# A change to a kernel

A Trainium2 kernel in raw Bass. Each change is traced through the code before it is run; then its result is given, and at the end why.

## The inputs

From the reference program:

~~~python
kernel_name = 'mk_macaron_d1_jaxref_r8_ff24c4'
~~~

The reference program's inputs, by name, type and shape:

~~~text
L0_attn_hidden_states: float32 [1, 2048, 256]
L0_attn_in_proj_w: float32 [256, 1344]
L0_attn_conv_w: float32 [768, 4]
L0_attn_conv_b: float32 [768]
L0_attn_A_log: float32 [64]
L0_attn_D: float32 [64]
L0_attn_dt_bias: float32 [64]
L0_attn_norm_w: float32 [512]
L0_attn_out_proj_w: float32 [512, 256]
L0_ffn_lut: float32 [16]
L0_ffn_gate_idx: int32 [688, 256]
L0_ffn_up_idx: int32 [688, 256]
L0_ffn_down_idx: int32 [256, 688]
~~~

## The kernel

This version passes the check below. Parts that the changes do not touch are left out, as marked.

~~~python
from contextlib import ExitStack
import concourse.bass as bass
from concourse import mybir
F32 = mybir.dt.float32
F32R = mybir.dt.float32r
I32 = mybir.dt.int32
ALU = mybir.AluOpType
ACT = mybir.ActivationFunctionType
P = 128
L = 2048
HID = 256
KC = HID // P
TILES = L // P
GT = 4
GROUPS = TILES // GT
GN = GT * P
FF = 688
FCH = 6
FLAST = FF - 5 * P
LUT = 16
INTER = 512
HEADS = 64
PD = INTER // HEADS
NS = 128
KCONV = 4
CONV = INTER + 2 * NS
PROJ = 2 * INTER + 2 * NS + HEADS
PCH = 11
# ... lines 29 to 31 left out
BLOCKS = L // Q
HG = 16
EPS = 1e-5
MUP_Z, MUP_X = 0.25, 0.5
GUC = 11
def split_mm(pe, out, w_hi, w_lo, x_hi, x_lo, start, stop):
# ... lines 38 to 44 stand in the diff
        gu_idx = sb("gu_idx", [P, GUC, HID], I32)
        dn_idx = sb("dn_idx", [P, 2, FF], I32)
        mask = [sb(f"mask{b}", [P, LUT, HID], F32R) for b in range(2)]
        lut = sb("lut_bc", [P, LUT])
        lut_h, lut_l = sb("lut_h", [P, LUT], F32R), sb("lut_l", [P, LUT], F32R)
        diag = sb("diag", [P, LUT, 2, P], F32R)
        win_raw = sb("win_raw", [P, KC, PROJ])
        wout_raw = sb("wout_raw", [P, 4, HID])
        bank = [ctx.enter_context(nc.psum_tensor(f"look{b}", [P, 2, 2, P], F32)) for b in range(2)]
        idx_pad, gate_in, up_in, mix_in, down_in, lut_in, x_in, small_in, win_in, wout_in = map(sem, (
            "idx_pad", "gate_in", "up_in", "mix_in", "down_in", "lut_in", "x_in", "small_in", "win_in", "wout_in"))
        lut_ok, diag_ok, mask_ok, prod_ok, evac_ok, zeroed, split_hi, wout_s, split_lo, ident_ok = map(sem, (
            "lut_ok", "diag_ok", "mask_ok", "prod_ok", "evac_ok", "zeroed", "split_hi", "wout_s", "split_lo",
            "ident_ok"))
# ... lines 59 to 76 stand in the diff
                sp.dma_start(T["conv_b"][:, :], A["conv_b"].rearrange("(k p) -> p k", p=P)).then_inc(small_in, 16)
                sp.dma_start(T["conv_w"][:, :, :], A["conv_w"].rearrange("(k p) j -> p k j", p=P)
                             ).then_inc(small_in, 16)
                for half in range(2):
                    r = slice(HEADS * half, HEADS * half + HEADS)
                    sp.dma_start(T["a_log"][r, :], A["A_log"].unsqueeze(1)).then_inc(small_in, 16)
                    sp.dma_start(T["dt_b"][r, :], A["dt_bias"].unsqueeze(1)).then_inc(small_in, 16)
                for hh in range(HG):
                    sp.dma_start(T["d_ch"][PD * hh:PD * hh + PD, :],
                                 A["D"].rearrange("(g h) -> h g", h=HG)[hh:hh + 1, :].broadcast_to([PD, 4])
                                 ).then_inc(small_in, 16)
            sp.wait_ge(x_in, 16)
            sp.wait_ge(small_in, 16 * (7 + HG))
        @block.gpsimd
        def _(pool):
            pool.memset(T["ident"][:, :], 0.0).then_inc(ident_ok, 1)
            pool.wait_ge(ident_ok, 1)
            pool.affine_select(out=T["ident"][:, :], in_=T["ident"][:, :], compare_op=ALU.not_equal, fill=1.0,
                               base=0, pattern=[[-1, P]], channel_multiplier=1).then_inc(ident_ok, 1)
            pool.memset(gu_idx[:, GUC - 1, :], LUT).then_inc(idx_pad, 1)
            pool.memset(T["ones"][:, :], 1.0)
# ... lines 98 to 103 stand in the diff
                               ALU.subtract)
            pool.tensor_tensor(win[:, 1, :, PCH - 1, HEADS:P], win_raw[:, :, PROJ - HEADS:PROJ],
                               win[:, 0, :, PCH - 1, HEADS:P].bitcast(F32), ALU.subtract)
            pool.wait_ge(split_hi, 3)
            pool.tensor_tensor(wout[:, 1, :, :], wout_raw[:, :, :], wout[:, 0, :, :].bitcast(F32), ALU.subtract)
        @block.vector
        def _(dve):
# ... lines 111 to 116 left out
            for k in range(LUT):
                for hl, part in enumerate((lut_h, lut_l)):
                    dve.tensor_scalar(diag[:, k, hl, :], T["ident"][:, :], part[:, k:k + 1].bitcast(F32), None,
                                      ALU.mult).then_inc(diag_ok, 1)
            def masks(b, src, n, unit):
                dve.wait_ge(prod_ok, unit + 1)
                for k in range(LUT):
# ... lines 124 to 132 stand in the diff
            masks(0, gu_idx[:, GUC - 1, :], HID, GUC - 1)
# ... lines 134 to 148 stand in the diff
                for n, (dst, rows) in enumerate(squares):
# ... lines 150 to 156 stand in the diff
            evac(0, GUC - 1, [(wgu[:, :, kc, GUC - 1, :], P) for kc in range(KC)])
            act.wait_ge(zeroed, 2)
            for n, (m, _, _, fs) in enumerate(DOWN):
                evac((GUC + n) % 2, GUC + n, [(wd[0:rows, :, f, P * m:P * m + P], rows) for f, rows in fs])
            act.wait_ge(wout_in, 16)
            act.wait_ge(small_in, 16 * (7 + HG))
            for k in range(4):
                act.activation(wout_raw[:, k, :], wout_raw[:, k, :], ACT.Copy,
                               scale=T["norm_w"][:, k:k + 1]).then_inc(wout_s, 1)
            act.wait_ge(wout_s, 4)
            act.activation(wout[:, 0, :, :], wout_raw[:, :, :], ACT.Copy).then_inc(split_hi, 1)
        @block.tensor
        def _(pe):
            pe.wait_ge(diag_ok, 2 * LUT)
            def lookup(b, unit):
                pe.wait_ge(evac_ok, unit + 1)
                for n in range(2):
                    for k in range(LUT):
                        if n == 0 and k % 4 == 0:
                            pe.wait_ge(mask_ok, unit * LUT + k + 4)
# ... lines 177 to 190 stand in the diff
        self.mv = sb("mv", [P, GT, 2])
# ... lines 192 to 255 stand in the diff
        gate = [ps(f"gate{b}", [P, GN]) for b in range(2)]
        up = [ps(f"up{b}", [P, GN]) for b in range(2)]
        down = [ps(f"down{b}", [P, 2, HID]) for b in range(2)]
        gate_ok, up_ok, silu_ok, h_ok, h_hi, h_lo = map(sem, ("gate_ok", "up_ok", "silu_ok", "h_ok", "h_hi", "h_lo"))
        down_ok, res_ok, hz, stored = map(sem, ("down_ok", "res_ok", "hz", "stored"))
        wgu, wd, x_res = T["wgu"], T["wd"], T["x_res"]
        xflat = x_res[:, :, :].rearrange("p t c -> p (t c)")
        PAIRS = GT // 2
        block = ctx.enter_context(nc.Block())
        def rows(c):
# ... lines 266 to 276 stand in the diff
                    dve.wait_ge(silu_ok, g * FCH + c + 1)
                    if c < FCH - 1:
                        dve.wait_ge(up_ok, g * (FCH - 1) + c + 1)
                        other = up[c % 2][:, :]
                    else:
                        other = gate[c % 2][64:64 + r, :]
                    dve.tensor_tensor(h[0:r, :], sg[c % 2][0:r, :], other, ALU.mult).then_inc(h_ok, 1)
                    dve.wait_ge(h_hi, g * FCH + c + 1)
                    dve.tensor_tensor(hT[0:r, 1, c, :], h[0:r, :], hT[0:r, 0, c, :].bitcast(F32),
                                      ALU.subtract).then_inc(h_lo, 1)
                    if ahead and c == 0:
                        norm.dve_stats(dve, g + 1)
                    if ahead and c == 2:
                        norm.dve_xn(dve, g + 1)
                    dve.wait_ge(h_lo, g * FCH + c + 1)
                if ahead:
                    norm.dve_lo(dve, g + 1)
                for j in range(PAIRS):
                    dve.wait_ge(down_ok, g * PAIRS + j + 1)
# ... lines 296 to 312 stand in the diff
                    act.wait_ge(gate_ok, g * FCH + c + 1)
                    act.activation(sg[c % 2][0:r, :], gate[c % 2][0:r, :], ACT.Silu).then_inc(silu_ok, 1)
                    act.wait_ge(h_ok, g * FCH + c + 3)
# ... lines 316 to 327 stand in the diff
                    pe.wait_ge(h_ok, g * FCH + c + 1)
                    parts = [(gate[c % 2], c, gate_ok), (up[c % 2], 5 + c, up_ok)] if c < FCH - 1 \
                        else [(gate[c % 2], GUC - 1, gate_ok)]
                    for bank, wc, done in parts:
                        for kc in range(KC):
# ... lines 333 to 354 stand in the diff
                for name in ("wgu", "wd"):
                    chip = T[name][tuple([slice(None)] * len(T[name].shape))].bitcast(F32)
                    sp.dma_start(T[name + "_dram"], chip).then_inc(stored, 16)
                sp.wait_ge(stored, 32)
            else:
                dst = out[0].rearrange("(t p) c -> p t c", p=P)
                for g in range(GROUPS):
# ... lines 362 to 372 stand in the diff
        bank = [ctx.enter_context(nc.psum_tensor(f"pj{b}", [P, GN], F32)) for b in range(4)]
        mm_ok, ev_ok, carry_v, carry_p, tap_v, tap_p = map(sem, ("mm_ok", "ev_ok", "carry_v", "carry_p", "tap_v", "tap_p"))
        w_ok, prod_ok, seen = map(sem, ("w_ok", "prod_ok", "seen"))
        win, cv, zs = T["win"], T["cv"], T["zs"]
        cw, cb = T["conv_w"], T["conv_b"]
        ORDER = (10, 8, 9, 4, 5, 6, 7, 0, 1, 2, 3)
        V_CH, P_CH = (0, 1, 2, 3), (4, 5)
        EV_FREE = 3
        block = ctx.enter_context(nc.Block())
        def evacuated(g, place):
            return g * PCH + (place + 1 + EV_FREE)
        @block.vector
# ... lines 385 to 398 stand in the diff
                    dst = cv[:, c, bass.ds(g * GN, GN)]
                    for k in range(HALO):
                        if k:
                            dve.wait_ge(tap_v, g * (HALO * len(V_CH)) + n)
                        dve.scalar_tensor_tensor(dst, pre[:, c, k:k + GN], cw[:, c, k:k + 1], dst,
                                                 ALU.mult, ALU.add).then_inc(tap_v, 1)
# ... lines 405 to 412 stand in the diff
        @block.gpsimd
# ... lines 414 to 424 stand in the diff
                    after(ev_ok, evacuated(g, ORDER.index(4 + c)))
                    for k in range(HALO):
                        if n or j:
                            after(tap_p, g * (HALO * len(P_CH)) + n)
                        pool.tensor_scalar(prod[:, :], pre[:, c, k:k + GN], cw[:, c, k:k + 1], None,
                                           ALU.mult).then_inc(prod_ok, 1)
                        n += 1
                        after(prod_ok, g * (HALO * len(P_CH)) + n)
# ... lines 433 to 446 stand in the diff
                    src = bank[place % 4][:, :]
                    if c < 4:
                        act.activation(zs[:, c, bass.ds(g * GN, GN)], src, ACT.Silu, scale=MUP_Z).then_inc(ev_ok, 1)
                    elif c < 4 + XCH:
                        x = c - 4
                        if x in V_CH:
                            act.wait_ge(carry_v, g * len(V_CH) + V_CH.index(x) + 1)
                        else:
                            act.wait_ge(carry_p, g * len(P_CH) + P_CH.index(x) + 1)
                        act.activation(pre[:, x, HALO:HALO + GN], src, ACT.Copy)
                        act.activation(cv[:, x, bass.ds(g * GN, GN)], src, ACT.Identity, scale=cw[:, x, HALO:HALO + 1],
                                       bias=cb[:, x:x + 1]).then_inc(ev_ok, 1)
# ... lines 459 to 470 stand in the diff
                    last_user = place - 4 if place >= 4 else PCH - 4 + (place + 1) % 4 - PCH
                    pe.wait_ge(ev_ok, g * PCH + max(last_user + 1 + EV_FREE, 1))
                    for kc in range(KC):
# ... lines 474 to 480 stand in the diff
            over_groups(pe, body)
def build_decay(nc, T):
    with ExitStack() as ctx:
        sb = lambda n, s, d=F32: ctx.enter_context(nc.sbuf_tensor(n, s, d))
        sem = lambda n: ctx.enter_context(nc.semaphore(n))
        H = L // 2
# ... lines 487 to 489 left out
        A = sb("A_neg", [P, 1])
# ... lines 491 to 493 left out
        pt_dt = ctx.enter_context(nc.psum_tensor("pt_dt", [P, HT, 2, HEADS], F32))
        pt_cp = ctx.enter_context(nc.psum_tensor("pt_cp", [P, HT, 2, HEADS], F32))
        pt_d = ctx.enter_context(nc.psum_tensor("pt_d", [HB, P], F32))
        abs_ok, exp_ok, ln_ok, eA_ok, a_ok, u_ok, nd_ok, s_ok, dt_ok, A_ok = map(sem, (
            "abs_ok", "exp_ok", "ln_ok", "eA_ok", "a_ok", "u_ok", "nd_ok", "s_ok", "dt_ok", "A_ok"))
        a0_ok, az_ok, cp_ok, dend_ok, dendT_ok, zero_ok, dma_ok = map(sem, (
            "a0_ok", "az_ok", "cp_ok", "dend_ok", "dendT_ok", "zero_ok", "dma_ok"))
        tr_d, tr_dt, tr_cp = map(sem, ("tr_d", "tr_dt", "tr_cp"))
        halves = [(k, slice(HEADS * k, HEADS * k + HEADS)) for k in range(2)]
        raw = T["dt_raw"]
        block = ctx.enter_context(nc.Block())
        def store_a(eng, k, r):
            eng.wait_ge(az_ok, 1)
            eng.dma_start(T["a_dram"].rearrange("b h i -> h b i")[:, HB * k:HB * k + HB, :],
                          a[r, :].rearrange("h (b i) -> h b i", i=Q)).then_inc(dma_ok, 16)
        @block.vector
        def _(dve):
# ... lines 511 to 515 left out
            dve.tensor_scalar(A[:, :], eA[:, :], -1.0, None, ALU.mult).then_inc(A_ok, 1)
# ... lines 517 to 541 left out
        def _(act):
# ... lines 543 to 551 left out
            act.activation(a[:, :], dt[:, :], ACT.Exp, scale=A[:, 0:1]).then_inc(a_ok, 1)
            store_a(act, *halves[1])
            act.wait_ge(tr_dt, 1)
            act.activation(T["dt_tok"][:, :, :].rearrange("p (k t) h -> p k t h", k=2),
                           pt_dt[:, :, :, :].rearrange("p t k h -> p k t h"), ACT.Copy)
            act.wait_ge(tr_cp, 1)
            for b in range(NB // 2, NB):
                for q in range(4):
                    act.activation(
                        T["cp_g"][Q * q:Q * q + Q, :, b, :].rearrange("p (k t) h -> p k t h", k=2),
                        pt_cp[Q * b:Q * b + Q, :, :, HG * q:HG * q + HG].rearrange("p t k h -> p k t h"), ACT.Copy)
# ... lines 563 to 566 left out
        def _(pe):
            pe.wait_ge(dt_ok, 2)
            for t in range(HT):
                last = pe.transpose(pt_dt[:, t, :, :].rearrange("p k h -> p (k h)"), dt[:, P * t:P * t + P],
                                    T["ident"][:, :])
            last.then_inc(tr_dt, 1)
            pe.wait_ge(cp_ok, 1)
            for t in range(HT):
                last = pe.transpose(pt_cp[:, t, :, :].rearrange("p k h -> p (k h)"), cp[:, P * t:P * t + P],
                                    T["ident"][:, :])
            last.then_inc(tr_cp, 1)
# ... lines 578 to 580 left out
        def _(sp):
            store_a(sp, *halves[0])
            sp.wait_ge(dendT_ok, 1)
            sp.dma_start(T["dend_dram"].rearrange("(k b) h -> b k h", k=2),
                         dendT[:, :].rearrange("b (k h) -> b k h", k=2)).then_inc(dma_ok, 16)
            sp.wait_ge(dma_ok, 48)
def build_scan(nc, T):
    with ExitStack() as ctx:
        sb = lambda n, s, d=F32: ctx.enter_context(nc.sbuf_tensor(n, s, d))
        ps = lambda n, s: ctx.enter_context(nc.psum_tensor(n, s, F32))
        sem = lambda n: ctx.enter_context(nc.semaphore(n))
        HI = HEADS * Q
        d0 = [sb(f"d0_{b}", [P, HI]) for b in range(2)]
        dend = [sb(f"dend_{b}", [P, NB, HEADS]) for b in range(2)]
        eye_q = sb("eye_q", [P, HG * Q])
        lmat = sb("lmat", [P, HEADS, Q])
        mmat = sb("mmat", [P, HEADS, Q])
        xbd = sb("xbd", [P, HEADS, NB, PD])
        xT = [sb(f"xs_{b}", [P, 4, P]) for b in range(4)]
# ... lines 600 to 612 left out
        ytr, outp = ps("ytr", [P, NB, P]), ps("outp", [P, HID])
        names = ("scan_ok", "smul_ok", "xs_ok", "bc_ok", "tr_ok", "gs_ok", "bm_ok", "xdt_ok", "xbd_ok", "xr_ok",
                 "m_ok", "new_ok", "add_ok", "yint_ok", "intra_ok", "yi_ok", "y_ok", "ytr_ok", "yf_ok", "sq_ok",
                 "u_ok", "uhi_ok", "ulo_ok", "red_ok", "ss_ok", "ve_ok", "rs_ok", "out_ok", "res_ok", "set_ok",
                 "eye_ok")
        s = {n: sem("c_" + n) for n in names}
        d0_in = [sem(f"d0_in{b}") for b in range(2)]
        dend_in = [sem(f"dend_in{b}") for b in range(2)]
        loaded = sem("ffn_loaded")
        FREE = dict(scan_ok=2, smul_ok=8, m_ok=2, yint_ok=2, new_ok=4, intra_ok=1, xdt_ok=1, bm_ok=4, gs_ok=1,
                    add_ok=2, y_ok=1, yf_ok=16, res_ok=1, xbd_ok=4, ytr_ok=1, sq_ok=1, uhi_ok=1, ss_ok=1,
                    out_ok=1, u_ok=1, ulo_ok=1, red_ok=1, ve_ok=2)
        PER = dict(smul_ok=4, new_ok=4, bm_ok=4, add_ok=4, xbd_ok=4, yf_ok=4)
        cv, zs, x_res, wout = T["cv"], T["zs"], T["x_res"], T["wout"]
# ... lines 627 to 630 left out
        def count(name, tile, after=0, part=0):
            i, c = tile
            per = PER.get(name, 1)
            base = FREE.get(name, 0) + (part if part else per)
            return times((i, c + after), per) + base
        def wait(eng, name, tile, after=0, part=0):
            value = count(name, tile, after, part)
            if tile[0] is not None or value > 0:
                eng.wait_ge(s[name], value)
# ... lines 640 to 651 left out
        def _(sp):
            with sp.Fori(0, TILES // 4) as i:
                for c in range(4):
                    tile = (i, c)
                    wait(sp, "scan_ok", tile, -2)
                    for b in range(NB):
                        src = T["a_dram"].rearrange("b h i -> b (h i)")[bass.ds(i * 16 + c * 4 + b, 1), :]
                        sp.dma_start(d0[c % 2][Q * b:Q * b + Q, :], src.broadcast_to([Q, HI])).then_inc(d0_in[c % 2], 16)
                    wait(sp, "smul_ok", tile, -2)
                    src = T["dend_dram"].rearrange("(t b) h -> t (b h)", b=NB)[bass.ds(i * 4 + c, 1), :]
                    sp.dma_start(dend[c % 2][:, :, :].rearrange("p b h -> p (b h)"),
                                 src.broadcast_to([P, NB * HEADS])).then_inc(dend_in[c % 2], 16)
            wait(sp, "xs_ok", (None, TILES - 1))
            wait(sp, "bc_ok", (None, TILES - 1))
            for name in ("wgu", "wd"):
                chip = T[name][tuple([slice(None)] * len(T[name].shape))].bitcast(F32)
                sp.dma_start(chip, T[name + "_dram"]).then_inc(loaded, 16)
            sp.wait_ge(loaded, 32)
        @block.scalar
        def _(act):
# ... lines 672 to 677 left out
            def silus(n):
                tok = bass.ds(times(n, P), P)
                wait(act, "yf_ok", n, -4)
                act.activation(xT[n[1] % 4][:, :, :], cv[:, 0:4, tok], ACT.Silu).then_inc(s["xs_ok"], 1)
                wait(act, "yint_ok", n, -4)
                act.activation(bc[n[1] % 4][:, :, :], cv[:, 4:6, tok], ACT.Silu).then_inc(s["bc_ok"], 1)
            def step(c, i, do_a, do_b, do_c):
                a, z = (i, c), (i, c - 2)
                if do_a:
                    wait(act, "tr_ok", a)
                    wait(act, "m_ok", a, -2)
                    act.activation(gs[c % 2][:, :], BG[:, NS:NS + Q], ACT.Copy).then_inc(s["gs_ok"], 1)
                    wait(act, "new_ok", a, -2)
                    for b in range(NB):
                        r = slice(Q * b, Q * b + Q)
                        act.activation(bm[c % 2][r, b, :], BG[r, 0:NS], ACT.Copy).then_inc(s["bm_ok"], 1)
# ... lines 694 to 713 left out
        def _(dve):
# ... lines 715 to 730 left out
            def step(c, i, do_a, do_b, do_c):
                a, b_, z = (i, c), (i, c - 1), (i, c - 2)
                if do_a:
# ... lines 734 to 737 left out
                    dve.tensor_tensor(xdt[:, :].rearrange("p (h d) -> p h d", d=PD),
                                      X[:, :].rearrange("p (h d) -> p h d", d=PD),
                                      dt.unsqueeze(2).broadcast_to([P, HEADS, PD]), ALU.mult).then_inc(s["xdt_ok"], 1)
                if do_c:
# ... lines 742 to 752 left out
                    dve.tensor_tensor(u[:, :].rearrange("p (g t) -> p g t", g=4),
                                      yf[:, :].rearrange("p (g t) -> p g t", g=4),
                                      zs[:, :, bass.ds(times(z, P), P)], ALU.mult).then_inc(s["u_ok"], 1)
# ... lines 756 to 775 left out
                if do_c:
                    wait(dve, "ss_ok", z)
                    dve.tensor_scalar(ve[:, :], BG[:, NS + Q:NS + Q + 1], 1.0 / INTER, EPS, ALU.mult, ALU.add
                                      ).then_inc(s["ve_ok"], 1)
# ... lines 780 to 783 left out
                if do_a:
# ... lines 785 to 787 left out
                    dve.tensor_tensor(xr[:, :].rearrange("p (h d) -> p h d", d=PD),
                                      xdt[:, :].rearrange("p (h d) -> p h d", d=PD),
                                      lmat[:, :, Q - 1:Q].broadcast_to([P, HEADS, PD]), ALU.mult
                                      ).then_inc(s["xr_ok"], 1)
                if do_b:
                    wait(dve, "yint_ok", b_)
                    wait(dve, "ytr_ok", b_, -1)
                    cp = T["cp_g"][:, :, :, :].rearrange("p t b h -> p (t b h)")[:, bass.ds(times(b_, HEADS), HEADS)]
                    dve.tensor_tensor(y[:, :].rearrange("p (h d) -> p h d", d=PD),
                                      yint[:, :, :].rearrange("p b (h d) -> p (b h) d", d=PD),
                                      cp.unsqueeze(2).broadcast_to([P, HEADS, PD]), ALU.mult).then_inc(s["yi_ok"], 1)
# ... lines 799 to 802 left out
                if do_c:
                    wait(dve, "out_ok", z)
                    wait(dve, "rs_ok", z)
                    xt = x_res[:, :, :].rearrange("p t c -> p (t c)")[:, bass.ds(times(z, HID), HID)]
                    dve.scalar_tensor_tensor(xt, outp[:, :], rstd[:, 0:1], xt, ALU.mult, ALU.add
                                             ).then_inc(s["res_ok"], 1)
            pipeline(dve, step)
        @block.gpsimd
        def _(pool):
# ... lines 812 to 818 left out
            for b in range(NB):
                part = eye_q[Q * b:Q * b + Q, :].rearrange("p (h i) -> p h i", i=Q)
                ins = pool.affine_select(out=part, in_=part, compare_op=ALU.not_equal, fill=1.0, base=0,
                                         pattern=[[0, HG], [-1, Q]], channel_multiplier=1)
            ins.then_inc(s["eye_ok"], 1)
            def step(c, i, do_a, do_b, do_c):
                a, b_, z = (i, c), (i, c - 1), (i, c - 2)
                if do_b:
                    pool.wait_ge(dend_in[(c - 1) % 2], half(b_) * 16)
                    for b in range(NB):
                        wait(pool, "add_ok", b_, 0, b) if b else wait(pool, "add_ok", b_, -1)
                        src = s0[(c - 1) % 2][:, :] if b == 0 else s123[:, b - 1, :]
                        pool.tensor_tensor(tmp[:, :].rearrange("p (h d) -> p h d", d=PD),
                                           src.rearrange("p (h d) -> p h d", d=PD),
                                           dend[(c - 1) % 2][:, b, :].unsqueeze(2).broadcast_to([P, HEADS, PD]),
                                           ALU.mult).then_inc(s["smul_ok"], 1)
                if do_c:
                    wait(pool, "ve_ok", z)
                    wait(pool, "res_ok", z, -1)
                    pool.tensor_tensor(rstd[:, :], ve[:, :], T["m_half"][:, 0:1], ALU.pow).then_inc(s["rs_ok"], 1)
                if do_a:
# ... lines 840 to 842 left out
                    pool.tensor_tensor(mmat[:, :, :], lmat[:, :, :],
                                       gs[c % 2][:, :].unsqueeze(1).broadcast_to([P, HEADS, Q]), ALU.mult
# ... lines 845 to 847 left out
        def _(pe):
# ... lines 849 to 861 left out
            def step(c, i, do_a, do_b, do_c):
                a, b_, z = (i, c), (i, c - 1), (i, c - 2)
                if do_a:
                    wait(pe, "xs_ok", a)
                    wait(pe, "xdt_ok", a, -1)
                    for g in range(4):
                        pe.transpose(X[:, P * g:P * g + P], xT[c % 4][:, g, :], T["ident"][:, :])
# ... lines 869 to 871 left out
                    wait(pe, "ve_ok", a, -3)
                    pe.transpose(BG[:, 0:NS], bc[c % 4][:, 0, :], T["ident"][:, :])
                    for b in range(NB):
                        r = slice(Q * b, Q * b + Q)
# ... lines 876 to 910 left out
                if do_c:
                    wait(pe, "ulo_ok", z)
                    wait(pe, "res_ok", z, -1)
                    for k in range(4):
                        ins = split_mm(pe, outp[:, :], uh[:, 0, k, :], uh[:, 1, k, :], wout[:, 0, k, :],
# ... lines 916 to 918 left out
def build(nc, A, out):
    T = {}
    for name, shape, dt in (("a_dram", (BLOCKS, HEADS, Q), F32), ("dend_dram", (BLOCKS, HEADS), F32),
                            ("wgu_dram", (P, 2, KC, GUC, P), F32), ("wd_dram", (P, 2, FCH, HID), F32)):
        T[name] = nc.dram_tensor(name, shape, dt, kind="Internal").ap()
    with ExitStack() as base:
        def put(stack, *tensors, side="left"):
            for name, shape, *dt in tensors:
                T[name] = stack.enter_context(nc.sbuf_tensor(f"{name}_{len(T)}", shape, (dt or [F32])[0], side=side))
        put(base, ("x_res", [P, TILES, HID]), ("wout", [P, 2, 4, HID], F32R), ("ident", [P, P]), ("ones", [P, 1]),
            ("m_half", [P, GT]), ("norm_w", [P, 4]), ("conv_b", [P, XCH]), ("conv_w", [P, XCH, KCONV]),
# ... lines 930 to 954 stand in the diff
            down="L0_ffn_down_idx")
def kernel(**inputs):
    import numpy as _np
    import concourse.bacc as _bacc
    from concourse.bass_utils import run_bass_kernel_spmd as _run
    nc = _bacc.Bacc("TRN2", target_bir_lowering=False, num_devices=1)
    arrays, args = {}, {}
    for short, name in _INS.items():
        a = _np.ascontiguousarray(inputs[name])
        arrays[f"in_{short}"] = a
        args[short] = nc.dram_tensor(f"in_{short}", a.shape, mybir.dt.from_np(a.dtype), kind="ExternalInput").ap()
    out = nc.dram_tensor("out_0", (1, L, HID), F32, kind="ExternalOutput").ap()
    build(nc, args, out)
    return _run(nc, [arrays], core_ids=[0]).results[0]["out_0"]
~~~

## The check

Each version is built for the chip and then run in the instruction-level simulator with its race detector on. The run must end, and the outputs must be finite and agree with the reference within bounds. A version can fail by a data race, a semaphore race, a deadlock, NaN or inf, wrong values, a read of memory that it has not written, or a refusal by the build. The simulator fills memory that was never written with NaN and refuses most reads of bytes that still belong to an earlier tile.

## Change 1, to the kernel above

~~~diff
--- before.py
+++ after.py
@@ -38,7 +38,7 @@
     pe.matmul(out, w_hi, x_hi, start=start, stop=False)
     pe.matmul(out, w_hi, x_lo, start=False, stop=False)
     return pe.matmul(out, w_lo, x_hi, start=False, stop=stop)
-def build_weights(nc, T, A):
+def build_weights(nc, T, A, norm):
     with ExitStack() as ctx:
         sb = lambda n, s, d=F32: ctx.enter_context(nc.sbuf_tensor(n, s, d))
         sem = lambda n: ctx.enter_context(nc.semaphore(n))
@@ -59,18 +59,21 @@
         win, wout, wgu, wd = T["win"], T["wout"], T["wgu"], T["wd"]
         DOWN = [(m, 2 * P * j, min(2 * P, FF - 2 * P * j), [(f, min(P, FF - P * f)) for f in (2 * j, 2 * j + 1)])
                 for m in range(2) for j in range(FCH // 2)]
+        x0_in = sem("x0_in")
+        x_in_dram = A["x"][0].rearrange("(t p) c -> p t c", p=P)
         block = ctx.enter_context(nc.Block())
         @block.sync
         def _(sp):
             sp.dma_start(lut[:, :], A["lut"].unsqueeze(0).broadcast_to([P, LUT])).then_inc(lut_in, 16)
-            sp.dma_start(gu_idx[:, 0:5, :], A["gate"][0:5 * P, :].rearrange("(c p) h -> p c h", p=P)
-                         ).then_inc(gate_in, 16)
+            for c in range(5):
+                sp.dma_start(gu_idx[:, c, :], A["gate"][c * P:c * P + P, :]).then_inc(gate_in, 16)
+            sp.dma_start(T["x_res"][:, 0:GT, :], x_in_dram[:, 0:GT, :]).then_inc(x0_in, 16)
             sp.wait_ge(idx_pad, 1)
             sp.dma_start(gu_idx[0:FLAST, 10, :], A["gate"][5 * P:FF, :]).then_inc(mix_in, 16)
             sp.dma_start(gu_idx[64:64 + FLAST, 10, :], A["up"][5 * P:FF, :]).then_inc(mix_in, 16)
             sp.dma_start(dn_idx[:, :, :], A["down"].rearrange("(c p) f -> p c f", p=P)).then_inc(down_in, 16)
             sp.dma_start(win_raw[:, :, :], A["in_w"].rearrange("(k p) n -> p k n", p=P)).then_inc(win_in, 16)
-            sp.dma_start(T["x_res"][:, :, :], A["x"][0].rearrange("(t p) c -> p t c", p=P)).then_inc(x_in, 16)
+            sp.dma_start(T["x_res"][:, GT:, :], x_in_dram[:, GT:, :]).then_inc(x_in, 16)
             sp.dma_start(wout_raw[:, :, :], A["out_w"].rearrange("(k p) n -> p k n", p=P)).then_inc(wout_in, 16)
             with nc.allow_non_contiguous_dma(reason="per-channel vectors, small"):
                 sp.dma_start(T["norm_w"][:, :], A["norm_w"].rearrange("(k p) -> p k", p=P)).then_inc(small_in, 16)
@@ -98,6 +101,7 @@
             pool.memset(T["m_half"][:, :], -0.5)
             for hl in range(2):
                 pool.memset(wd[:, hl, FCH - 1, :].bitcast(F32), 0.0).then_inc(zeroed, 1)
+            norm.pool_rstd(pool, 0)
             pool.wait_ge(split_hi, 2)
             pool.tensor_tensor(win[:, 1, :, :, :].rearrange("p k c n -> p k (c n)")[:, :, 0:PROJ], win_raw[:, :, :],
                                win[:, 0, :, :, :].rearrange("p k c n -> p k (c n)")[:, :, 0:PROJ].bitcast(F32),
@@ -124,9 +128,16 @@
                     dve.tensor_scalar(mask[b][:, k, 0:n], src, float(k), None, ALU.is_equal).then_inc(mask_ok, 1)
             dve.sem_inc(prod_ok, 2)
             gu = gu_idx[:, :, :].rearrange("p c h -> p (c h)")
-            dve.wait_ge(gate_in, 16)
+            for unit in range(2):
+                dve.wait_ge(gate_in, 16 * 2)
+                masks(unit, gu_idx[:, unit, :], HID, unit)
+            dve.wait_ge(gate_in, 16 * 5)
             dve.wait_ge(up_in, 16)
-            with dve.Fori(0, GUC // 2) as i:
+            dve.wait_ge(x0_in, 16)
+            norm.dve_start(dve)
+            norm.dve_stats(dve, 0)
+            norm.dve_xn(dve, 0)
+            with dve.Fori(1, GUC // 2) as i:
                 for b in range(2):
                     masks(b, gu[:, bass.ds(i * (2 * HID) + b * HID, HID)], HID, i * 2 + b)
             dve.wait_ge(mix_in, 32)
@@ -134,15 +145,17 @@
             dve.wait_ge(down_in, 16)
             for n, (m, f0, cols, _) in enumerate(DOWN):
                 masks((GUC + n) % 2, dn_idx[:, m, f0:f0 + cols], cols, GUC + n)
+            norm.dve_lo(dve, 0)
         @block.scalar
         def _(act):
             act.dma_start(gu_idx[:, 5:10, :], A["up"][0:5 * P, :].rearrange("(c p) h -> p c h", p=P)
                           ).then_inc(up_in, 16)
-            act.wait_ge(win_in, 16)
-            act.activation(win[:, 0, :, :, :].rearrange("p k c n -> p k (c n)")[:, :, 0:PROJ], win_raw[:, :, :],
-                           ACT.Copy).then_inc(split_hi, 1)
-            act.activation(win[:, 0, :, PCH - 1, HEADS:P], win_raw[:, :, PROJ - HEADS:PROJ], ACT.Copy
-                           ).then_inc(split_hi, 1)
+            def win_hi():
+                act.wait_ge(win_in, 16)
+                act.activation(win[:, 0, :, :, :].rearrange("p k c n -> p k (c n)")[:, :, 0:PROJ], win_raw[:, :, :],
+                               ACT.Copy).then_inc(split_hi, 1)
+                act.activation(win[:, 0, :, PCH - 1, HEADS:P], win_raw[:, :, PROJ - HEADS:PROJ], ACT.Copy
+                               ).then_inc(split_hi, 1)
             act.sem_inc(evac_ok, 2)
             def evac(b, unit, squares):
                 act.wait_ge(prod_ok, unit + 3)
@@ -150,7 +163,11 @@
                     ins = act.activation(dst, bank[b][0:rows, n, :, :], ACT.Copy)
                 ins.then_inc(evac_ok, 1)
             gu = wgu[:, :, :, :, :].rearrange("p l k c n -> p l k (c n)")
-            with act.Fori(0, GUC // 2) as i:
+            for unit in range(2):
+                evac(unit, unit, [(wgu[:, :, kc, unit, :], P) for kc in range(KC)])
+            norm.act_hi(act, 0)
+            win_hi()
+            with act.Fori(1, GUC // 2) as i:
                 for b in range(2):
                     cols = bass.ds(i * (2 * P) + b * P, P)
                     evac(b, i * 2 + b, [(gu[:, :, kc, cols], P) for kc in range(KC)])
@@ -177,14 +194,17 @@
                         ins = pe.matmul(bank[b][:, n, :, :], mask[b][:, k, P * n:P * n + P], diag[:, k, :, :],
                                         start=k == 0, stop=k == LUT - 1)
                 ins.then_inc(prod_ok, 1)
-            with pe.Fori(0, GUC // 2) as i:
+            for unit in range(2):
+                lookup(unit, unit)
+            norm.pe_transpose(pe, 0)
+            with pe.Fori(1, GUC // 2) as i:
                 for b in range(2):
                     lookup(b, i * 2 + b)
             for unit in range(GUC - 1, GUC + len(DOWN)):
                 lookup(unit % 2, unit)
 class Norm:
-    def __init__(self, nc, ctx, T, tag):
-        sb = lambda n, s, d=F32: ctx.enter_context(nc.sbuf_tensor(tag + n, s, d))
+    def __init__(self, nc, ctx, T, tag, side="left"):
+        sb = lambda n, s, d=F32: ctx.enter_context(nc.sbuf_tensor(tag + n, s, d, side=side))
         sem = lambda n: ctx.enter_context(nc.semaphore(tag + n))
         self.T = T
         self.stats = sb("stats", [P, GT, 6])
@@ -192,64 +212,68 @@
         self.ve = sb("ve", [P, GT])
         self.rstd = sb("rstd", [P, GT])
         self.xn = sb("xn", [P, GT, HID])
-        self.xT = sb("xT", [P, 2, KC, GN], F32R)
+        self.xT = sb("xT", [P, 2, KC, L], F32R)
+        self.base = 0
         self.pt = [ctx.enter_context(nc.psum_tensor(f"{tag}pt{k}", [P, GN], F32)) for k in range(KC)]
         self.stat_ok, self.mv_ok, self.ve_ok, self.rstd_ok = map(sem, ("stat_ok", "mv_ok", "ve_ok", "rstd_ok"))
         self.xn_ok, self.pt_ok, self.hi_ok, self.lo_ok = map(sem, ("xn_ok", "pt_ok", "hi_ok", "lo_ok"))
         self.stat_seen = sem("stat_seen")
     def rows(self, g, t):
+        g = g % GROUPS if isinstance(g, int) else g
         x = self.T["x_res"][:, :, :].rearrange("p t c -> p (t c)")
         return x[:, bass.ds(g * (GT * HID) + t * HID, HID)]
+    def tokens(self, g):
+        return bass.ds((g % GROUPS if isinstance(g, int) else g) * GN, GN)
     def dve_start(self, dve):
         dve.sem_inc(self.lo_ok, KC)
         dve.sem_inc(self.pt_ok, 1)
     def dve_stats(self, dve, g):
         for t in range(GT):
             dve.bn_stats(self.stats[:, t, :], self.rows(g, t)).then_inc(self.stat_ok, 1)
-        dve.wait_ge(self.stat_ok, g * GT + GT)
+        dve.wait_ge(self.stat_ok, (g + self.base) * GT + GT)
         dve.sem_inc(self.stat_seen, 1)
         for t in range(GT):
             dve.bn_aggr(self.mv[:, t, :], self.stats[:, t, :]).then_inc(self.mv_ok, 1)
-        dve.wait_ge(self.mv_ok, g * GT + GT)
+        dve.wait_ge(self.mv_ok, (g + self.base) * GT + GT)
         dve.tensor_scalar(self.ve[:, :], self.mv[:, :, 1], EPS, None, ALU.add).then_inc(self.ve_ok, 1)
     def pool_rstd(self, pool, g):
-        pool.wait_ge(self.ve_ok, g + 1)
+        pool.wait_ge(self.ve_ok, g + self.base + 1)
         pool.tensor_tensor(self.rstd[:, :], self.ve[:, :], self.T["m_half"][:, 0:GT], ALU.pow).then_inc(self.rstd_ok, 1)
     def dve_xn(self, dve, g):
-        dve.wait_ge(self.rstd_ok, g + 1)
-        dve.wait_ge(self.pt_ok, g + 1)
+        dve.wait_ge(self.rstd_ok, g + self.base + 1)
+        dve.wait_ge(self.pt_ok, g + self.base + 1)
         for t in range(GT):
             dve.tensor_scalar(self.xn[:, t, :], self.rows(g, t), self.mv[:, t, 0:1], self.rstd[:, t:t + 1],
                               ALU.subtract, ALU.mult).then_inc(self.xn_ok, 1)
     def pe_transpose(self, pe, g):
-        pe.wait_ge(self.xn_ok, g * GT + GT)
-        pe.wait_ge(self.lo_ok, g * KC + KC)
+        pe.wait_ge(self.xn_ok, (g + self.base) * GT + GT)
+        pe.wait_ge(self.lo_ok, (g + self.base) * KC + KC)
         for kc in range(KC):
             for t in range(GT):
                 last = pe.transpose(self.pt[kc][:, P * t:P * t + P], self.xn[:, t, P * kc:P * kc + P],
                                     self.T["ident"][:, :])
         last.then_inc(self.pt_ok, 1)
     def act_hi(self, act, g):
-        act.wait_ge(self.pt_ok, g + 2)
+        act.wait_ge(self.pt_ok, g + self.base + 2)
         for kc in range(KC):
-            act.activation(self.xT[:, 0, kc, :], self.pt[kc][:, :], ACT.Copy).then_inc(self.hi_ok, 1)
+            act.activation(self.xT[:, 0, kc, self.tokens(g)], self.pt[kc][:, :], ACT.Copy).then_inc(self.hi_ok, 1)
     def dve_lo(self, dve, g):
         for kc in range(KC):
-            dve.wait_ge(self.hi_ok, g * KC + kc + 1)
-            dve.tensor_tensor(self.xT[:, 1, kc, :], self.pt[kc][:, :], self.xT[:, 0, kc, :].bitcast(F32),
+            dve.wait_ge(self.hi_ok, (g + self.base) * KC + kc + 1)
+            dve.tensor_tensor(self.xT[:, 1, kc, self.tokens(g)], self.pt[kc][:, :], self.xT[:, 0, kc, self.tokens(g)].bitcast(F32),
                               ALU.subtract).then_inc(self.lo_ok, 1)
     def pe_ready(self, pe, g, kc):
-        pe.wait_ge(self.lo_ok, g * KC + kc + 1 + KC)
-def over_groups(eng, body):
+        pe.wait_ge(self.lo_ok, (g + self.base) * KC + kc + 1 + KC)
+def over_groups(eng, body, last_too=False):
     with eng.Fori(0, GROUPS - 1) as g:
         body(g, True)
-    body(GROUPS - 1, False)
-def build_ffn(nc, T, tag, out=None):
+    body(GROUPS - 1, last_too)
+def build_ffn(nc, T, tag, norm, out=None):
     with ExitStack() as ctx:
         sb = lambda n, s, d=F32: ctx.enter_context(nc.sbuf_tensor(tag + n, s, d))
         ps = lambda n, s: ctx.enter_context(nc.psum_tensor(tag + n, s, F32))
         sem = lambda n: ctx.enter_context(nc.semaphore(tag + n))
-        norm = Norm(nc, ctx, T, tag)
+        first = out is None
         hT = sb("hT", [P, 2, FCH, GN], F32R)
         sg = [sb(f"sg{b}", [P, GN]) for b in range(2)]
         h = sb("h", [P, GN])
@@ -266,11 +290,12 @@
             return P if c < FCH - 1 else FLAST
         @block.vector
         def _(dve):
-            norm.dve_start(dve)
             dve.sem_inc(h_ok, 2)
-            norm.dve_stats(dve, 0)
-            norm.dve_xn(dve, 0)
-            norm.dve_lo(dve, 0)
+            if not first:
+                norm.dve_start(dve)
+                norm.dve_stats(dve, 0)
+                norm.dve_xn(dve, 0)
+                norm.dve_lo(dve, 0)
             def body(g, ahead):
                 for c in range(FCH):
                     r = rows(c)
@@ -296,17 +321,22 @@
                     xt = xflat[:, bass.ds(g * (GT * HID) + j * (2 * HID), 2 * HID)]
                     dve.scalar_tensor_tensor(xt, down[j][:, :, :].rearrange("p t c -> p (t c)"), 0.5, xt,
                                              ALU.mult, ALU.add).then_inc(res_ok, 1)
-            over_groups(dve, body)
+            over_groups(dve, body, first)
         @block.gpsimd
         def _(pool):
             pool.memset(hT[:, 0, FCH - 1, :].bitcast(F32), 0.0).then_inc(hz, 1)
             pool.memset(hT[:, 1, FCH - 1, :].bitcast(F32), 0.0).then_inc(hz, 1)
-            with pool.Fori(0, GROUPS) as g:
-                norm.pool_rstd(pool, g)
+            if not first:
+                norm.pool_rstd(pool, 0)
+            with pool.Fori(0, GROUPS - 1) as g:
+                norm.pool_rstd(pool, g + 1)
+            if first:
+                norm.pool_rstd(pool, GROUPS)
         @block.scalar
         def _(act):
             act.wait_ge(hz, 2)
-            norm.act_hi(act, 0)
+            if not first:
+                norm.act_hi(act, 0)
             def body(g, ahead):
                 for c in range(FCH):
                     r = rows(c)
@@ -316,12 +346,13 @@
                     act.activation(hT[0:r, 0, c, :], h[0:r, :], ACT.Copy).then_inc(h_hi, 1)
                 if ahead:
                     norm.act_hi(act, g + 1)
-            over_groups(act, body)
+            over_groups(act, body, first)
         @block.tensor
         def _(pe):
             pe.sem_inc(res_ok, PAIRS)
             pe.wait_ge(hz, 2)
-            norm.pe_transpose(pe, 0)
+            if not first:
+                norm.pe_transpose(pe, 0)
             x_hi, x_lo = norm.xT[:, 0], norm.xT[:, 1]
             def body(g, ahead):
                 for c in range(FCH):
@@ -333,22 +364,22 @@
                             if wc == 0:
                                 norm.pe_ready(pe, g, kc)
                             last = split_mm(pe, bank[:, :], wgu[:, 0, kc, wc, :], wgu[:, 1, kc, wc, :],
-                                            x_hi[:, kc, :], x_lo[:, kc, :], kc == 0, kc == KC - 1)
+                                            x_hi[:, kc, norm.tokens(g)], x_lo[:, kc, norm.tokens(g)],
+                                            kc == 0, kc == KC - 1)
                         last.then_inc(done, 1)
                 if ahead:
                     norm.pe_transpose(pe, g + 1)
-                for t in range(GT):
-                    if t % 2 == 0:
-                        pe.wait_ge(res_ok, g * PAIRS + t // 2 + 1)
-                    for c in range(FCH):
-                        if t == 0:
-                            pe.wait_ge(h_lo, g * FCH + c + 1)
-                        last = split_mm(pe, down[t // 2][:, t % 2, :], hT[:, 0, c, P * t:P * t + P],
-                                        hT[:, 1, c, P * t:P * t + P], wd[:, 0, c, :], wd[:, 1, c, :],
-                                        c == 0, c == FCH - 1)
-                    if t % 2:
-                        last.then_inc(down_ok, 1)
-            over_groups(pe, body)
+                for j in range(PAIRS):
+                    pe.wait_ge(res_ok, g * PAIRS + j + 1)
+                    for t, chunks in ((0, range(FCH - 1)), (1, range(FCH - 1)), (0, (FCH - 1,)), (1, (FCH - 1,))):
+                        tok = slice(P * (2 * j + t), P * (2 * j + t) + P)
+                        for c in chunks:
+                            if j == 0 and t == 0:
+                                pe.wait_ge(h_lo, g * FCH + c + 1)
+                            last = split_mm(pe, down[j][:, t, :], hT[:, 0, c, tok], hT[:, 1, c, tok],
+                                            wd[:, 0, c, :], wd[:, 1, c, :], c == 0, c == FCH - 1)
+                    last.then_inc(down_ok, 1)
+            over_groups(pe, body, first)
         @block.sync
         def _(sp):
             if out is None:
@@ -362,11 +393,11 @@
                     sp.wait_ge(res_ok, (g + 2) * PAIRS)
                     sp.dma_start(dst[:, g * GT:g * GT + GT, :], x_res[:, g * GT:g * GT + GT, :]).then_inc(stored, 16)
                 sp.wait_ge(stored, 16 * GROUPS)
-def build_in_proj(nc, T):
+def build_in_proj(nc, T, norm):
     with ExitStack() as ctx:
         sb = lambda n, s, d=F32: ctx.enter_context(nc.sbuf_tensor(n, s, d))
         sem = lambda n: ctx.enter_context(nc.semaphore(n))
-        norm = Norm(nc, ctx, T, "m_")
+        norm.base = GROUPS
         HALO = KCONV - 1
         pre = sb("pre", [P, XCH, HALO + GN])
         prod = sb("prod", [P, GN])
@@ -385,14 +416,11 @@
         def _(dve):
             dve.tensor_scalar(cw[:, :, :], cw[:, :, :], MUP_X, None, ALU.mult).then_inc(w_ok, 1)
             dve.memset(pre[:, 0:len(V_CH), 0:HALO], 0.0).then_inc(carry_v, len(V_CH))
-            norm.dve_start(dve)
-            norm.dve_stats(dve, 0)
-            norm.dve_xn(dve, 0)
-            norm.dve_lo(dve, 0)
             dve.wait_ge(w_ok, 1)
             def body(g, ahead):
                 if ahead:
                     norm.dve_stats(dve, g + 1)
+                    norm.dve_xn(dve, g + 1)
                 n = 0
                 for c in V_CH:
                     dve.wait_ge(ev_ok, evacuated(g, ORDER.index(4 + c)))
@@ -405,8 +433,6 @@
                         n += 1
                     dve.wait_ge(tap_v, g * (HALO * len(V_CH)) + n)
                     dve.tensor_copy(pre[:, c, 0:HALO], pre[:, c, GN:GN + HALO]).then_inc(carry_v, 1)
-                    if ahead and c == 0:
-                        norm.dve_xn(dve, g + 1)
                 if ahead:
                     norm.dve_lo(dve, g + 1)
             over_groups(dve, body)
@@ -414,11 +440,12 @@
         def _(pool):
             pool.memset(pre[:, len(V_CH):XCH, 0:HALO], 0.0).then_inc(carry_p, len(P_CH))
             pool.wait_ge(w_ok, 1)
-            norm.pool_rstd(pool, 0)
             def after(sem, value):
                 pool.wait_ge(sem, value)
                 pool.sem_inc(seen, 1)
             def body(g, ahead):
+                if ahead:
+                    norm.pool_rstd(pool, g + 1)
                 n = 0
                 for j, c in enumerate(P_CH):
                     dst = cv[:, c, bass.ds(g * GN, GN)]
@@ -433,14 +460,11 @@
                         pool.tensor_tensor(dst, dst, prod[:, :], ALU.add).then_inc(tap_p, 1)
                     after(tap_p, g * (HALO * len(P_CH)) + n)
                     pool.tensor_copy(pre[:, c, 0:HALO], pre[:, c, GN:GN + HALO]).then_inc(carry_p, 1)
-                    if ahead and j == 0:
-                        norm.pool_rstd(pool, g + 1)
             over_groups(pool, body)
         @block.scalar
         def _(act):
             act.sem_inc(ev_ok, EV_FREE)
             act.wait_ge(w_ok, 1)
-            norm.act_hi(act, 0)
             def body(g, ahead):
                 for place, c in enumerate(ORDER):
                     act.wait_ge(mm_ok, g * PCH + place + 1)
@@ -459,12 +483,11 @@
                     else:
                         act.activation(T["dt_raw"][:, bass.ds(g * GN, GN)], src, ACT.Identity,
                                        bias=T["dt_b"][:, 0:1]).then_inc(ev_ok, 1)
-                if ahead:
-                    norm.act_hi(act, g + 1)
+                    if ahead and place == 8:
+                        norm.act_hi(act, g + 1)
             over_groups(act, body)
         @block.tensor
         def _(pe):
-            norm.pe_transpose(pe, 0)
             x_hi, x_lo = norm.xT[:, 0], norm.xT[:, 1]
             def body(g, ahead):
                 for place, c in enumerate(ORDER):
@@ -474,7 +497,7 @@
                         if place == 0:
                             norm.pe_ready(pe, g, kc)
                         last = split_mm(pe, bank[place % 4][:, :], win[:, 0, kc, c, :], win[:, 1, kc, c, :],
-                                        x_hi[:, kc, :], x_lo[:, kc, :], kc == 0, kc == KC - 1)
+                                        x_hi[:, kc, norm.tokens(g)], x_lo[:, kc, norm.tokens(g)], kc == 0, kc == KC - 1)
                     last.then_inc(mm_ok, 1)
                     if ahead and place == 6:
                         norm.pe_transpose(pe, g + 1)
@@ -930,25 +953,26 @@
             ("a_log", [P, 1]), ("dt_b", [P, 1]), ("d_ch", [P, 4]))
         ffn_w = (("wgu", [P, 2, KC, GUC, P], F32R), ("wd", [P, 2, FCH, HID], F32R))
         with ExitStack() as win_s:
+            norm = Norm(nc, win_s, T, "n1_", side="right")
             put(win_s, ("win", [P, 2, KC, PCH, P], F32R), side="right")
             with ExitStack() as ffn1:
                 put(ffn1, *ffn_w)
-                build_weights(nc, T, A)
-                build_ffn(nc, T, "f1_")
+                build_weights(nc, T, A, norm)
+                build_ffn(nc, T, "f1_", norm)
             mamba = ExitStack()
             put(mamba, ("cv", [P, XCH, L]), ("zs", [P, 4, L]), ("dt_tok", [P, TILES, HEADS]),
                 ("cp_g", [P, TILES, NB, HG]))
             raw = ExitStack()
             put(raw, ("dt_raw", [P, L]))
-            build_in_proj(nc, T)
+            build_in_proj(nc, T, norm)
         build_decay(nc, T)
         raw.close()
         build_scan(nc, T)
         mamba.close()
         with ExitStack() as ffn2:
             for name, shape, dt in ffn_w:
-                again = ffn2.enter_context(nc.sbuf_tensor(name + "_again", shape, dt))
-            build_ffn(nc, T, "f2_", out)
+                ffn2.enter_context(nc.sbuf_tensor(name + "_again", shape, dt))
+            build_ffn(nc, T, "f2_", Norm(nc, ffn2, T, "n2_"), out)
 _INS = dict(x="L0_attn_hidden_states", in_w="L0_attn_in_proj_w", conv_w="L0_attn_conv_w", conv_b="L0_attn_conv_b",
             A_log="L0_attn_A_log", D="L0_attn_D", dt_bias="L0_attn_dt_bias", norm_w="L0_attn_norm_w",
             out_w="L0_attn_out_proj_w", lut="L0_ffn_lut", gate="L0_ffn_gate_idx", up="L0_ffn_up_idx",
~~~

### Trace

1. The hunks, in order.
- `build_weights` takes `norm`. There is a new `x0_in`, and five gate DMAs on `gate_in` replace one. `x_res` is loaded in two parts, on `x0_in` and `x_in`.
- Pool gains `pool_rstd(pool, 0)`.
- DVE, ACT and PE peel units 0 and 1 and run norm group 0 between them and `Fori(1, 5)`, except for `dve_lo`, which DVE runs last.
- `Norm` gets `side`, `base`, modulo rows, and `xT` of L columns.
- `over_groups` gets `last_too`.
- `build_ffn` drops its first-group norm when `first`, and runs a fifth norm at the end.
- The down projection is reordered by `j`, `t` and chunks within each `down[j]` bank.
- `build_in_proj` sets `base = GROUPS`. It drops its own first norm and moves `dve_xn`, `pool_rstd` and `act_hi`.
- `build` places the shared Norm on the right side, and gives FFN 2 its own.

2. Gate loads. Five DMAs add 16 each, up to 80, while `dve.wait_ge(gate_in, 16 * 2)` guards units 0 and 1. Can other increments meet 32? All five are issued back to back on SP with no wait between them. The Trainium skill's DMA page says that HWDGE completion is not FIFO per issuing engine, and that partial increments of DMAs sharing a semaphore can fill a count. So 32 may be reached with part of chunk 0 missing. The later wait for 80 is a full total and is sound. The wait for 32 remains a possible fault, dependent on completion order and on how the detector treats one queue.

3. `x_res`. Tiles 0..3 arrive under `x0_in`, and DVE waits for 16 before `dve_stats(dve, 0)`, which reads only columns 0..1023. Tiles 4..15 arrive under `x_in`, which SP waits for before the block ends. The two destinations are disjoint, and this closes.

4. Norm group 0 in the weights block.
- `dve_start` gives `lo_ok` 2 and `pt_ok` 1. `dve_stats` brings `stat_ok` and `mv_ok` to 4 and `ve_ok` to 1.
- Pool's wait for 1 passes and `rstd_ok` becomes 1. `dve_xn` needs `rstd_ok` 1 and `pt_ok` 1, and gives `xn_ok` 4.
- PE waits for 4 and `lo_ok` 2, then `pt_ok` becomes 2. ACT waits for 2, and `hi_ok` becomes 2. `dve_lo` takes `lo_ok` to 4.

Is there a cycle? PE looks up units 0 and 1 before transposing, and DVE has made those masks before its norm. ACT evacuates both units before `act_hi`. Pool waits for `ve_ok` before the `win` low parts, which nobody in the DVE chain needs. No cycle.

5. `T["m_half"]`. Pool writes it by memset with no increment, then reads it in the `pow` within the same block. The wait between them is on `ve_ok`, whose DVE chain shows no dependency on that memset. Each Q7 core handles its own 16 partitions, so no other core's bytes are read. The only separation from a detector's view is the two `zeroed` memsets, whose semaphore Pool does not await. This stays a possible race report.

6. Peeled loops. `Fori(1, 5)` with `i * 2 + b` gives units 2..9, and unit 10 follows. For unit 2, `evac_ok` must reach 3: 2 free plus the unit 0 evacuation. `mask_ok` must reach 2·16+4 = 36. Both agree with the peeled units.

7. Norm counts across blocks. FFN 1 normalises groups 1, 2, 3 in the loop and group 4 in `body(3, True)`. Pool runs `g + 1` for g=0..2, then `GROUPS`, four in all. Five `dve_lo` calls bring `lo_ok` to 2+10 = 12. In `build_in_proj`, g=0 with base 4 waits for 4·2+kc+3 = 11 and 12, which are met. Row 4 wraps to 0, whose residual was written in body 0. Token columns 0..511 of `xT` are replaced after group 0's matmuls have long finished. These close.

8. In-proj moves. PE transposes after place 6, and ACT runs `act_hi` after place 8. For places 7 and 8 PE needs evacuations of earlier places only, and `dve_xn` runs at the start of the body. Pool's `pool_rstd` is first in its body, so DVE is not blocked by Pool's taps. No cycle.

9. Space. Weights block in bytes per partition: base about 25,300; `wgu` and `wd` 34,816; local tensors 80,960; `win` 22,528; norm 37,024. The sum is about 200,600, below about 208 KiB. In-proj sums to about 197,600. PSUM in the FFN is 6 banks plus 2 for `pt`, which is 8. These fit.

10. Down projection. `down = [ps(f"down{b}", [P, 2, HID]) ...]` is 2·256·4 = 2,048 bytes, exactly one bank, holding t=0 in columns 0..255 and t=1 in columns 256..511. Formerly t=0 ran all six chunks before t=1 began.

The new order at j=0 is:
- (0, chunks 0..4): c=0 passes `start=True`, and the partial sum S0 builds up.
- (1, chunks 0..4): c=0 again passes `c == 0`, so `start=True` with t=0 still open.
- (0, chunk 5): `start=False`.
- (1, chunk 5): `start=False`, last.

What does the second start do to t=0? The Trainium skill's PSUM page says that `first_mm` clears the written bits over the whole 2 KiB bank in each quadrant written, and that an open group's next matmul without it overwrites its partial sum. Both outputs span 128 partitions, hence all four quadrants. The first of chunk 5's three matmuls for t=0 finds its bits clear and overwrites S0. The other two then add to it. The result for t=0 is chunk 5 alone.

11. Reach of step 10. For t=1, nothing starts in the bank after its own c=0, so it stays whole. At j=1 the same happens in `down[1]`. Thus in every group tiles 0 and 2 lose chunks 0..4, 640 of 688 hidden channels. The residual adds half of the remainder, finite, in both FFNs. No data value or timing avoids it, and no line zeroes or restores the bank. The `h_lo` waits are still covered: t=0 at j=0 waits 1..5 and then 6 before chunk 5 is read.

12. Weighing. The partial wait on `gate_in` could be reported earlier as a semaphore race, and `m_half` as a data race, but the `gate_in` report depends on completion order or on the detector's model of one queue. The cleared accumulation bits follow from program order on PE alone and hold on every schedule. The forecast is finite outputs that disagree with the reference, with a semaphore race on `gate_in` as the main alternative.

Verdict before the run: it gives wrong values (chance of passing: 7 in 100).

### Result

The version failed with a semaphore race.

~~~text
SemaphoreRace: DVE (I-152) waits for semaphore $110 gate_in >= 32, which can be met by SP (I-53) (incremented it to 16), SP (I-54) (incremented it to 32) and also by SP (I-56) (incremented it to 64), SP (I-57) (incremented it to 80): on hardware the wait may pass after either.
~~~

## Trying a fix

Step 2 found it: DVE's wait for `gate_in` >= 32 can pass on increments of I-56 and I-57 instead of I-53 and I-54. The first two loads need a semaphore of their own. Steps 5 and 10 name two further faults, mended here too: unawaited `m_half` and the second bank start.

~~~diff
--- before.py
+++ after.py
@@ -60,5 +60,5 @@
         DOWN = [(m, 2 * P * j, min(2 * P, FF - 2 * P * j), [(f, min(P, FF - P * f)) for f in (2 * j, 2 * j + 1)])
                 for m in range(2) for j in range(FCH // 2)]
-        x0_in = sem("x0_in")
+        x0_in, gate0_in, half_ok = map(sem, ("x0_in", "gate0_in", "half_ok"))
         x_in_dram = A["x"][0].rearrange("(t p) c -> p t c", p=P)
         block = ctx.enter_context(nc.Block())
@@ -67,5 +67,6 @@
             sp.dma_start(lut[:, :], A["lut"].unsqueeze(0).broadcast_to([P, LUT])).then_inc(lut_in, 16)
             for c in range(5):
-                sp.dma_start(gu_idx[:, c, :], A["gate"][c * P:c * P + P, :]).then_inc(gate_in, 16)
+                sp.dma_start(gu_idx[:, c, :], A["gate"][c * P:c * P + P, :]
+                             ).then_inc(gate0_in if c < 2 else gate_in, 16)
             sp.dma_start(T["x_res"][:, 0:GT, :], x_in_dram[:, 0:GT, :]).then_inc(x0_in, 16)
             sp.wait_ge(idx_pad, 1)
@@ -99,7 +100,8 @@
             pool.memset(gu_idx[:, GUC - 1, :], LUT).then_inc(idx_pad, 1)
             pool.memset(T["ones"][:, :], 1.0)
-            pool.memset(T["m_half"][:, :], -0.5)
+            pool.memset(T["m_half"][:, :], -0.5).then_inc(half_ok, 1)
             for hl in range(2):
                 pool.memset(wd[:, hl, FCH - 1, :].bitcast(F32), 0.0).then_inc(zeroed, 1)
+            pool.wait_ge(half_ok, 1)
             norm.pool_rstd(pool, 0)
             pool.wait_ge(split_hi, 2)
@@ -130,7 +132,7 @@
             gu = gu_idx[:, :, :].rearrange("p c h -> p (c h)")
             for unit in range(2):
-                dve.wait_ge(gate_in, 16 * 2)
+                dve.wait_ge(gate0_in, 16 * 2)
                 masks(unit, gu_idx[:, unit, :], HID, unit)
-            dve.wait_ge(gate_in, 16 * 5)
+            dve.wait_ge(gate_in, 16 * 3)
             dve.wait_ge(up_in, 16)
             dve.wait_ge(x0_in, 16)
@@ -378,5 +380,6 @@
                                 pe.wait_ge(h_lo, g * FCH + c + 1)
                             last = split_mm(pe, down[j][:, t, :], hT[:, 0, c, tok], hT[:, 1, c, tok],
-                                            wd[:, 0, c, :], wd[:, 1, c, :], c == 0, c == FCH - 1)
+                                            wd[:, 0, c, :], wd[:, 1, c, :],
+                                            t == 0 and c == 0, t == 1 and c == FCH - 1)
                     last.then_inc(down_ok, 1)
             over_groups(pe, body, first)
~~~

Both gate waits now ask for full totals, 32 on `gate0_in` and 48 on `gate_in`, so no later load can stand in. Pool awaits its own `m_half` memset. One start per `down[j]` bank clears it; t=1 finds clear bits, overwrites its own columns, and t=0 keeps its sum. The main risk is how the simulator takes a first matmul without start, or some ordering fault in left-out lines. A pass is more likely than not. Chance of passing: 77 in 100.

The patched version passed the check.

The pass confirms the patched version in the simulator; it was not run on a chip. Waits at the full totals of 32 and 48 cure the race, and the new chunk order stays. The try's "two further faults" counts `m_half`, which step 5 calls only a possible report. No run tested the `half_ok` hunk or the start and stop hunk alone. Unit 0 still waits for chunk 1 too, as in the change; one semaphore per chunk would separate them.

## Why change 1 failed

By the DMA page of the Trainium skill, up to 16 engines finish independently and HWDGE completion is not FIFO per issuing engine, so DMAs in flight on one semaphore can fill each other's count. On a chip, `masks` could then compare stale indices. Before the change, one gate DMA on `gate_in` was awaited at its full 16, which protected these lines.

The trace in hindsight. Step 2 found the race, then left it open on "how the detector treats one queue". The skill page it cites had already settled that one queue gives no completion order. Step 12 then ranked it below the PSUM fault as dependent on completion order. That assumed a semaphore race must strike in the run to be reported, though the check names the class itself. The DVE wait also stands in the weights block, before any down projection, so it is met first.

Steps 10 and 11 hold by the PSUM page, but their outcome was not run.

Step 5's `m_half` pair was not reported either. The patched version adds `half_ok` there; whether the check would have objected is not run.

To carry over. When several DMAs share a semaphore, as after a split, check every wait below the full total of those in flight. It is safe only if each increment that it does not count is ordered after the wait or after the increments that it counts. Rank such a wait by where it stands in the program, even if another fault later on is certain.
